# A change to a kernel

A Trainium2 kernel in raw Bass. Each change is traced through the code before it is run; then its result is given, and at the end why.

## The inputs

From the reference program:

~~~python
kernel_name = 'mk_decoder_postln_d1_seqx_r8_9a57c4'
~~~

The reference program's inputs, by name, type and shape:

~~~text
x: float32 [2, 256, 512]
ctx_4096: float32 [2, 512, 512]
L0_attn_ln_w: float32 [512]
L0_attn_ln_b: float32 [512]
L0_attn_Wq: float32 [512, 512]
L0_attn_Wk: float32 [128, 512]
L0_attn_Wv: float32 [128, 512]
L0_attn_Wo: float32 [512, 512]
L0_xattn_x1_scale: float32 [1]
L0_xattn_x1_zp: float32 [1]
L0_xattn_x2_scale: float32 [1]
L0_xattn_x2_zp: float32 [1]
L0_ffn_gate_qweight: int32 [64, 1376]
L0_ffn_gate_scales: float32 [4, 1376]
L0_ffn_gate_qzeros: int32 [4, 172]
L0_ffn_gate_g_idx: int32 [512]
L0_ffn_up_qweight: int32 [64, 1376]
L0_ffn_up_scales: float32 [4, 1376]
L0_ffn_up_qzeros: int32 [4, 172]
L0_ffn_up_g_idx: int32 [512]
L0_ffn_down_qweight: int32 [172, 512]
L0_ffn_down_scales: float32 [10, 512]
L0_ffn_down_qzeros: int32 [10, 64]
L0_ffn_down_g_idx: int32 [1376]
~~~

## The kernel

This version passes the check below. Parts that the changes do not touch are left out, as marked.

~~~python
from contextlib import ExitStack
import concourse.bass as bass
from concourse import mybir
F32, BF16, FP16, I32 = mybir.dt.float32, mybir.dt.bfloat16, mybir.dt.float16, mybir.dt.int32
ALU, ACT, AX = mybir.AluOpType, mybir.ActivationFunctionType, mybir.AxisListType
P = 128
B, S, D = 2, 256, 512
TILES = B * S // P
TPB = S // P
DC = D // P
HEADS, KV, DH = 32, 8, 16
REP = HEADS // KV
QKC = (HEADS + KV) * DH // P
WQ, WK, WV = 0, HEADS * DH, (HEADS + KV) * DH
WALL = (HEADS + 2 * KV) * DH
HALF = P // 2
QKW = P + HALF
SET = 8
SETS = HEADS // SET
PAIRS = SET // 2
KROWS = 4 * DH + 2
INTER = 1376
FC = -(-INTER // P)
GU, GD = D // P, INTER // P
MAGIC = 12582912.0
QB = 127.0
LN_EPS = 1e-5
ACT_MIN = 1e-5
PIECES = [(0, 512), (512, 512), (1024, INTER - 1024)]
def fwidth(j):
    return min(P, INTER - j * P)
def down_rows(j):
    if j < 8:
        return j, 8
    if j < 10:
        return 1024 + (j - 8), 2
    return 1280, 1
def gather_units():
    return [("gu", (m, c, p)) for p in range(len(PIECES)) for m in (1, 0) for c in range(DC)] + \
           [("down", j) for j in range(FC)]
def post_steps(b):
    return [(k, b) for k in ("attn_max", "attn_round", "attn_T", "attn_proj", "attn_ln", "ln_round", "ln_T",
                             "ctx_mm", "ctx_ln", "x2_T")]
SLOTS = B * SETS * PAIRS
MAX_LEAD = 8
SPLIT_END_AT = 4
CTX_REST_AT = 12
GU_SLOTS = 16
POST_FIRST, POST_END = 2, 8
DOWN_FIRST = 4
FFN_FIRST, FFN_EARLY = 8, 8
FILL = (1, 1, 0, 2, 1, 1, 1, 1, 1, 2)
DOWN_EARLY = 1
DOWN_CUTS = [(0, 4), (4, 8), (8, FC)]
def spread(steps, first, last):
    return [(first + n * (last - first) // len(steps), step) for n, step in enumerate(steps)]
def make_plan():
    ctx = [("ctx_op", (b, part, k)) for b in range(B) for part in range(2) for k in range(4)]
    plan = [("const", 0), ("wsum", 0), ("ln1_stats", 0), ("ln1", 0), ("xqT", 0), ("xqT", 1), ("ln1_stats", 1),
            ("wscale", 0), ("ln1", 1)] + ctx[:3] + [("xqT", 2)] + ctx[3:4] + [("xqT", 3)] + ctx[4:10] + \
           [("weights", 0), ("rowscale", 0), ("rowscale", 1), ("indices", 0)]
    ctx = ctx[10:]
    between = [("v", t) for t in range(TILES)] + [("onehots", n) for n in range(3)]
    for b in range(B):
        for c in (QKC - 1, *range(QKC - 1)):
            plan += [("qk", (b, c))] + between[:1]
            between = between[1:]
            if (b, c) in ((1, QKC - 4), (1, QKC - 3), (1, QKC - 2)):
                plan += [("scale_power", c - (QKC - 4))] + ctx[:1]
                ctx = ctx[1:]
    plan += [("qk_end", 0)]
    plan += [("split", 0)] + ctx[:2] + [("ints", 0)]
    ctx = ctx[2:]
    maxima = [("max", (s, q, pair)) for s in range(B * SETS) for q in range(TPB) for pair in range(PAIRS)]
    def max_steps(first, last):
        out = []
        for kind, (s, q, pair) in maxima[first:last]:
            out.append((kind, (s, q, pair)))
            if (q, pair) == (0, 0) and s >= 1:
                out.append(("maxT", s - 1))
            if pair == PAIRS - 1:
                out.append(("max_end", (s, q)))
        if first < len(maxima) <= last:
            out.append(("maxT", B * SETS - 1))
        return out
    extra = {z: [] for z in range(SLOTS + 1)}
    gather = gather_units()
    gu, down = gather[:6 * 4], gather[6 * 4:]
    half = SLOTS // B
    for z, step in spread(gu, 0, GU_SLOTS) + spread(post_steps(0), half + POST_FIRST, half + POST_END) + \
            spread(down, max(GU_SLOTS, half + DOWN_FIRST), SLOTS):
        extra[z].append(step)
    ffn = [("ffn", (0, j)) for j in range(FC)]
    for z, step in spread(ffn[:FFN_EARLY], half + FFN_FIRST, SLOTS):
        extra[z].append(step)
    ffn = ffn[FFN_EARLY:]
    lead = max_steps(0, 2 * MAX_LEAD)
    for n, step in enumerate(lead):
        plan += [step]
        if n == SPLIT_END_AT:
            plan += [("split_end", 0)]
        elif n == CTX_REST_AT:
            plan += ctx
    for z in range(SLOTS):
        ms = max_steps(2 * (z + MAX_LEAD), 2 * (z + MAX_LEAD) + 2)
        st, e, values = [("st", (z // 2, z % 2))], [x for x in extra[z] if x[0] != "ffn"], []
        if z % 2 == 0 and z >= 2:
            values += [("pv", z // 2 - 1)]
# ... lines 109 to 119 left out
    fill = ffn[:]
    for u in range(TPB):
        fill += [("down_mm", (0, u, c)) for c in range(3)] + [("down_out", (0, u))]
    for n, step in enumerate(post):
        plan += [step] + fill[:FILL[n]]
        fill = fill[FILL[n]:]
# ... lines 126 to 133 left out
    for step in plan:
        if step[0] in ("gu", "down"):
            out += late + [("pre", step)]
            late = [step]
        elif step[0] in ("max", "norm", "attn_max", "attn_proj", "ctx_mm"):
            out += [step] + late
            late = []
        elif step[0] in ("st", "ffn", "down_mm"):
# ... lines 142 to 146 left out
def decoder_layer(nc, x, ctx, wT, woT, ln_w, ln_b, qscal, gidx, sc_all, zq_all, qg, qu, qd, cst, shifts, out):
    plan = make_plan()
    with ExitStack() as stack:
        def sb(name, shape, dt):
            return stack.enter_context(nc.sbuf_tensor(name, shape, dt))
        def sem(name):
            return stack.enter_context(nc.semaphore(name))
# ... lines 154 to 157 left out
        region_a = sb("region_a", [P, FC * 2 * S], F32)
        w_raw = region_a[:, 0:DC * WALL].rearrange("p (c n) -> p c n", c=DC)
# ... lines 160 to 168 left out
                           for n in range(2))
        wo_q = sb("wo_q", [P, DC, D], BF16)
        qk_stack = sb("qk_stack", [P, B, HEADS + KV, S], FP16)
        w_f32 = region_a[:, FC * 2 * S - 2 * D - 128:FC * 2 * S - 128].rearrange("p (a n) -> p a n", a=2)
        w_down = [region_a[:, FC * S + j * D:FC * S + (j + 1) * D] for j in range(DOWN_EARLY)] + \
                 [qk_stack[:, :, :, :].rearrange("p b h t -> p (b h t)")[:, 2 * j * D:2 * (j + 1) * D].bitcast(F32)
                  for j in range(FC - DOWN_EARLY)]
        probs = sb("probs", [P, 2, PAIRS * 2 * S], F32)
# ... lines 177 to 213 left out
        row_s = sb("row_s", [P, TILES, 4], F32)
# ... lines 215 to 221 left out
        ones = probs_flat[:, 2 * D - P:2 * D]
        diag = probs_flat[:, 0:TILES * P].rearrange("p (u t) -> p u t", u=TILES)
        w_abs = probs_flat[:, DC * D:2 * DC * D].rearrange("p (c n) -> p c n", c=DC)
        def w_halves(m, c, piece):
            n0, nn = PIECES[piece]
            both = w_gu[:, m, c, n0:n0 + nn].bitcast(FP16)
            return both[:, 0:nn], both[:, nn:2 * nn]
        def tmp16(u):
            return tmp[:, u, 0, 0:D // 2].bitcast(BF16)
# ... lines 231 to 234 left out
        inv_n = small[:, 4:8]
        wsum = small[:, 8:12]
        wmean = small[:, 12:16]
        wscale = small[:, 16:20]
# ... lines 239 to 248 left out
        st_bank = stack.enter_context(nc.psum_tensor("st_bank", [P, 4, 512], F32))
        dve_bank = [stack.enter_context(nc.psum_tensor(f"dve_bank{i}", [P, 512], F32)) for i in range(2)]
        pv_bank = stack.enter_context(nc.psum_tensor("pv_bank", [P, 512], F32))
        act_bank = stack.enter_context(nc.psum_tensor("act_bank", [P, 512], F32))
        in_x, in_w, in_wo = [sem(f"in_x{b}") for b in range(B)], sem("in_w"), sem("in_wo")
# ... lines 254 to 256 left out
        dve_step = sem("dve_step")
        pool_step = sem("pool_step")
        pair_full, pair_free = sem("pair_full"), [sem(f"pair_free{a}") for a in range(2)]
        bank_full, bank_free = sem("bank_full"), sem("bank_free")
        abank_full, abank_done = sem("abank_full"), sem("abank_done")
        wsum_ready, wscale_ready, w_scaled = sem("wsum_ready"), sem("wscale_ready"), sem("w_scaled")
        w_ready = sem("w_ready")
        const_ready = sem("const_ready")
        var_ready, rstd_ready = sem("var_ready"), sem("rstd_ready")
        norm_ready, scaled_ready = sem("norm_ready"), sem("scaled_ready")
        diag_ready, vscale_ready = sem("diag_ready"), sem("vscale_ready")
        rowq_ready = sem("rowq_ready")
        halves_ready = sem("halves_ready")
        scratch_ready = [[sem(f"scratch_ready{b}_{g}") for g in range(3)] for b in range(B)]
# ... lines 271 to 290 left out
        scratch = nc.dram_tensor("qk_scratch", [B, QKC, 2, P, S], FP16, kind="Internal").ap()
        units = gather_units()
        qk_steps = [i for kind, i in plan if kind == "qk"]
        st_items, n = {}, 0
        for kind, i in plan:
# ... lines 296 to 299 left out
        for kind, i in plan:
            if kind == "ffn":
                ffn_items[i] = n
            if kind in ("wscale", "rowscale", "qk", "ctx_sum", "max", "norm", "ffn") or \
                    (kind == "scale_power" and i >= 1) or (kind == "down_mm" and i[0] > 0 and i[2] == 0):
                n += 1
            if kind in ("attn_proj", "ctx_mm"):
                n += TPB
        def wait_taken(eng, item):
            eng.wait_ge(pair_free[item % 2], item // 2 + 1)
        def wait_exp(eng, n, part):
            wait_taken(eng, st_items["st", (n, part)])
        block = stack.enter_context(nc.Block())
        taken = {}
        n = 0
        for kind, i in plan:
# ... lines 316 to 319 left out
        def unit_size(unit):
            kind, i = unit
            return (P, PIECES[i[2]][1]) if kind == "gu" else (fwidth(i), D)
        class Ring:
            def __init__(self, slots):
                self.n, self.slots = 0, slots
            def fill(self, eng, free):
                if self.n >= self.slots:
                    eng.wait_ge(free, self.n - self.slots + 1)
                self.n += 1
                return (self.n - 1) % self.slots
            def take(self, eng, full):
                self.n += 1
                eng.wait_ge(full, self.n)
                return (self.n - 1) % self.slots
        class Pairs:
            def __init__(self):
                self.n = 0
            def fill(self, pe):
                if self.n >= 2:
                    pe.wait_ge(pair_free[self.n % 2], self.n // 2)
                self.n += 1
                return (self.n - 1) % 2
            def take(self, eng=None):
                self.n += 1
                if eng is not None:
                    eng.wait_ge(pair_full, self.n)
                return (self.n - 1) % 2
        @block.sync
        def _(sp):
            xt = x.rearrange("b (u p) d -> p (b u) d", p=P)
            sp.dma_start(state[:, 0:TPB, :], xt[:, 0:TPB, :]).then_inc(in_x[0], 16)
            sp.dma_start(gb[:, 0, :], ln_w.partition_broadcast(P)).then_inc(in_gb, 16)
            sp.dma_start(gb[:, 1, :], ln_b.partition_broadcast(P)).then_inc(in_gb, 16)
            sp.dma_start(ident[:, :], cst[:, 0:P]).then_inc(in_cst, 16)
            sp.dma_start(w_raw, wT).then_inc(in_w, 16)
            sp.dma_start(state[:, TPB:, :], xt[:, TPB:, :]).then_inc(in_x[1], 16)
            sp.dma_start(wo_raw, woT).then_inc(in_wo, 16)
            sp.dma_start(scal[:, :], qscal).then_inc(in_s, 16)
# ... lines 359 to 364 left out
            for kind, i in plan:
                if kind == "qk":
# ... lines 367 to 381 left out
                    if c == QKC - 2:
                        sp.wait_ge(scratch_ready[b][2], 16 * (QKC - 2))
                        for r, dst in rows:
                            sp.dma_start(dst[:, SET:HEADS, :].rearrange("d (c j) t -> d c (j t)", j=SET),
                                         scratch[b, 1:QKC - 1, r // 2].rearrange("c (d j) t -> d c (j t)", d=DH)).then_inc(stack_ready[b][1], 16)
                if kind == "weights":
                    for b in range(B):
                        sp.dma_start(ctx_raw[:, b, :, :], ctx[:, b, :, :]).then_inc(in_ctx[b], 16)
                if kind == "rowscale" and i == B - 1:
                    sp.wait_ge(w_ready, 2)
                    sp.dma_start(s_f32[0:96, :], sc_all).then_inc(in_sc, 16)
                    sp.dma_start(packed[0], qg).then_inc(in_q, 16)
                    sp.dma_start(packed[1], qu).then_inc(in_q, 16)
                    sp.dma_start(packed_down[:, :, :], qd).then_inc(in_qd, 16)
                if kind == "maxT":
                    s = i
                    sp.wait_ge(abank_done, taken["maxT", s, s])
                    b, h0 = s // SETS, SET * (s % SETS)
                    for a in range(2):
# ... lines 401 to 410 left out
        def _(pe):
            ring, aring, pairs = Ring(2), Ring(1), Pairs()
            rows = [0]
            def transpose_rows(k, t=None):
                if t is None:
                    rows[0] += 1
                    pe.wait_ge(rowq_ready, rows[0])
                else:
                    pe.wait_ge(x1_cast, t + 1)
                aring.fill(pe, abank_done)
                dst = act_bank[:, 0:D // 2].bitcast(BF16)
                src = tmp16(k)
                for c in range(DC):
                    last = pe.transpose(dst[:, c * P:(c + 1) * P], src[:, c * P:(c + 1) * P], ident16[:, :])
                last.then_inc(abank_full, 1)
            for kind, i in plan:
                if kind == "wscale":
                    pe.wait_ge(wsum_ready, 4)
                    k = ring.fill(pe, bank_free)
                    pe.matmul(dve_bank[k][:, 0:4], ones[:, :], wsum, start=True, stop=True).then_inc(bank_full, 1)
                if kind == "xqT":
                    if i == 0:
                        pe.wait_ge(const_ready, 1)
                    transpose_rows(i % TPB)
                if kind == "rowscale":
                    b = i
                    pe.wait_ge(diag_ready, b + 1)
                    k = ring.fill(pe, bank_free)
                    for u in range(TPB):
                        last = pe.matmul(dve_bank[k][:, u * P:(u + 1) * P], ones[:, :], diag[:, TPB * b + u, :], start=True, stop=True)
                    last.then_inc(bank_full, 1)
                if kind == "qk":
                    b, c = i
# ... lines 444 to 538 left out
                if kind == "pv":
                    n = i
                    s, kc = n // TPB, n % TPB
                    b, g0 = s // SETS, (SET * (s % SETS)) // REP
                    if n == 0:
                        pe.wait_ge(abank_done, taken["v", TILES - 1, TILES - 1])
                    if kc == 0 and s >= 1:
                        pe.wait_ge(oT_ready, s)
                    wait_exp(pe, n, 0)
# ... lines 548 to 638 left out
        def _(act):
            aring, pairs = Ring(1), Pairs()
            rows_scaled = [0]
            def scale_rows(src):
                for u in range(TPB):
                    rows_scaled[0] += 1
                    act.wait_ge(norm_ready, rows_scaled[0])
                    act.activation(tmp[:, u, 1, :], src(u), ACT.Copy, scale=amax[:, u, 2:3]).then_inc(scaled_ready, 1)
            def evacuate_rows(t):
                aring.take(act, abank_full)
                act.activation(rowT[:, :, t * P:(t + 1) * P],
                               act_bank[:, 0:D // 2].bitcast(BF16).rearrange("p (c t) -> p c t", c=DC),
                               ACT.Copy).then_inc(abank_done, 1)
            def cast(n):
                kk, nn = unit_size(units[n])
                act.wait_ge(unpacked, n + 1)
                if n >= 2:
                    wait_taken(act, st_items[units[n - 2]])
                act.activation(nib16[0:kk, n % 2, 0:nn], nibbles[0:kk, n % 2, 0:nn], ACT.Copy).then_inc(nib_ready, 1)
            for j in range(SET):
                act.dma_start(trig[j::SET, :, :].rearrange("d a t -> d (a t)"), cst[0:DH, P:P + 2 * S]).then_inc(in_trig, 16)
            for kind, i in plan:
                if kind == "wsum":
                    act.wait_ge(in_w, 16)
                    for n, (a, e) in enumerate(((WQ, WK), (WK, WV), (WV, WALL))):
                        act.activation(w_abs[:, :, 0:e - a], w_raw[:, :, a:e], ACT.Abs,
                                       accum_out=wsum[:, n:n + 1]).then_inc(wsum_ready, 1)
                        act.wait_ge(wsum_ready, n + 1)
                    act.wait_ge(in_wo, 16)
                    act.activation(w_abs[:, :, :], wo_raw, ACT.Abs, accum_out=wsum[:, 3:4]).then_inc(wsum_ready, 1)
                if kind == "wscale":
                    act.wait_ge(wscale_ready, 1)
                    turned = w_turn.rearrange("p (k c d j) -> p k c j d", k=DC, c=QKC, j=SET)
                    raw = w_raw[:, :, 0:WV].rearrange("p k (c j d) -> p k c j d", c=QKC, j=SET)
                    for kc in range(DC):
                        act.activation(turned[:, kc, 0:QKC - 1, :, :], raw[:, kc, 0:QKC - 1, :, :], ACT.Copy, scale=wscale[:, 0:1])
                    act.activation(turned[:, :, QKC - 1, :, :], raw[:, :, QKC - 1, :, :], ACT.Copy, scale=wscale[:, 1:2])
                    act.activation(w_raw[:, :, WV:WALL], w_raw[:, :, WV:WALL], ACT.Copy, scale=wscale[:, 2:3]).then_inc(w_scaled, 1)
                    act.activation(wo_raw, wo_raw, ACT.Copy, scale=wscale[:, 3:4]).then_inc(w_scaled, 1)
                if kind == "xqT":
                    evacuate_rows(i)
                if kind == "qk":
# ... lines 681 to 684 left out
                if kind == "v":
                    aring.take(act, abank_full)
                    act.wait_ge(vscale_ready, i // TPB + 1)
                    act.wait_ge(v_cleared, 1)
                    act.activation(v_rows[:, i, :, 0:DH], act_bank[:, 0:P].rearrange("p (g d) -> p g d", g=KV),
                                   ACT.Copy, scale=row_s[:, i, 1:2]).then_inc(abank_done, 1)
                if kind == "ctx_op":
                    b, part, k = i
                    raw, quantised = (m[:, b, 2 * part:2 * part + 2, :] for m in (ctx_raw, ctx_q))
                    if k == 0:
                        act.wait_ge(in_ctx[b], 16)
                        act.wait_ge(const_ready, 2)
                    else:
                        act.wait_ge(ctx_step, 3 * (2 * b + part) + k)
                    if k == 0:
# ... lines 700 to 794 left out
        def _(pool):
            n = 0
            steps = [0]
            def done(ins):
                steps[0] += 1
                ins.then_inc(pool_step, 1)
                pool.wait_ge(pool_step, steps[0])
            done(pool.memset(v_rows[:, :, :, :], 0.0))
            pool.memset(v_rows[:, :, :, DH:DH + 1], 1.0).then_inc(v_cleared, 1)
            pool.wait_ge(v_cleared, 1)
            pool.memset(qk_stack[4 * DH:KROWS, :, HEADS:, :], -1.0).then_inc(rows_cleared, 1)
            pool.wait_ge(rows_cleared, 1)
            pool.wait_ge(const_ready, 1)
            for kind, i in plan:
                if kind in ("ln1_stats", "attn_proj", "ctx_mm", "down_out"):
                    for t in [TPB * i[0] + i[1]] if kind == "down_out" else range(TPB * i, TPB * i + TPB):
                        n += 1
                        pool.wait_ge(var_ready, n)
                        pool.tensor_tensor(rstd[:, t:t + 1], mv[:, t, 2:3], half_neg, ALU.pow).then_inc(rstd_ready, 1)
                        pool.wait_ge(rstd_ready, n)
                if kind == "pre" and units.index(i) >= 1 and units[units.index(i) - 1][0] == "gu":
                    k = units.index(i) - 1
                    high, low = w_halves(*units[k][1])
                    pool.wait_ge(high_w, k + 1)
                    pool.tensor_tensor(low, w_f32[:, k % 2, 0:unit_size(units[k])[1]], high, ALU.subtract).then_inc(low_w, 1)
                    pool.wait_ge(low_w, k + 1)
                if kind == "indices":
                    pool.wait_ge(in_s, 80)
                    f = gixf
                    done(pool.tensor_copy(f[:, 0, :], gix[:, :]))
                    gu_cols, d_cols = slice(0, 2 * DC), slice(2 * DC, 19)
                    for cols, g in ((gu_cols, GU), (d_cols, GD)):
                        done(pool.tensor_scalar(f[:, 1, cols], f[:, 0, cols], 0.0, float(g), ALU.is_lt, ALU.mult))
                    done(pool.tensor_tensor(f[:, 2, :], f[:, 0, :], f[:, 1, :], ALU.add))
                    for cols, g in ((gu_cols, GU), (d_cols, GD)):
                        done(pool.tensor_scalar(f[:, 0, cols], f[:, 2, cols], 0.0, float(g - 1), ALU.max, ALU.min))
                    for k in range(19):
                        done(pool.tensor_scalar(onehotT[:, k, :], rowcode[:, 0 if k < DC else 1 if k < 2 * DC else 2, :],
                                                f[:, 0, k:k + 1], None, ALU.is_equal))
                    pool.sem_inc(onehotT_ready, 1)
                    done(pool.memset(s_rows[96:P, :].bitcast(F32), 0.0))
                    done(pool.memset(z_rows[0:96, :].bitcast(F32), 0.0))
                if kind == "split":
                    pool.wait_ge(s_split, 2)
                    pool.tensor_tensor(s_rest[0:96, :], s_f32[0:96, :], s_part[0:96, :], ALU.subtract).then_inc(s_rest_ready, 1)
                    pool.wait_ge(s_rest_ready, 1)
                if kind == "ints":
                    pool.wait_ge(z_ints_ready, 1)
                    z = z_int[96:P, :, :]
                    for dst, src in ((z_rows[96:P, 0:1024].rearrange("p (v i) -> p v i", v=8), z[:, :, 0:128]),
                                     (z_rows[96:P, 1024:1280].rearrange("p (c i r) -> p r c i", c=2, r=4),
                                      z[:, :, 128:160].rearrange("p (r c) i -> p r c i", c=2)),
                                     (z_rows[96:P, 1280:INTER].rearrange("p (i v) -> p v i", v=8), z[:, :, 160:172])):
                        done(pool.tensor_scalar(dst, src, -1.0, -1.0, ALU.mult, ALU.add))
                    pool.sem_inc(z_ready, 1)
                if kind == "split_end":
                    pool.wait_ge(s_split, 4)
                    pool.tensor_tensor(s_rows[64:96, :], s_rest[64:96, :], s_part[64:96, :], ALU.subtract).then_inc(srows_ready, 1)
                    pool.wait_ge(srows_ready, 1)
        @block.vector
        def _(dve):
            ring = Ring(2)
            steps, lns, scaled = [0], [0], [0]
            def link(*instructions):
                for ins in instructions:
                    steps[0] += 1
                    ins.then_inc(dve_step, 1)
                dve.wait_ge(dve_step, steps[0])
            def statistics(tiles):
                link(*[dve.bn_stats(stats[:, t, 0:6], state[:, t, :]) for t in tiles])
                link(*[dve.bn_aggr(mv[:, t, 0:2], stats[:, t, 0:6]) for t in tiles])
                for t in tiles:
                    dve.tensor_scalar(mv[:, t, 2:3], mv[:, t, 1:2], LN_EPS, None, ALU.add).then_inc(var_ready, 1)
                lns[0] += len(tiles)
            def normalise(tiles):
                dve.wait_ge(rstd_ready, lns[0])
                link(*[dve.tensor_scalar(state[:, t, :], state[:, t, :], mv[:, t, 0:1], rstd[:, t:t + 1],
                                         ALU.subtract, ALU.mult) for t in tiles])
            def unpack(n):
                kind, i = units[n]
                kk, nn = unit_size(units[n])
                if kind == "gu":
                    m, c, piece = i
                    n0 = PIECES[piece][0]
                    src, amount = packed[m][:, n0:n0 + nn], shift[:, c:c + 1]
                else:
                    part = 0 if i < 8 else 1 if i < 10 else 2
                    if i == 0:
                        dve.wait_ge(in_qd, 16)
                    src, amount = packed_down[0:kk, part, :], shift[0:kk, DC + i:DC + i + 1]
                dve.tensor_scalar(nibbles[0:kk, n % 2, 0:nn], src, amount, 15, ALU.logical_shift_right,
                                  ALU.bitwise_and).then_inc(unpacked, 1)
            def quantise_rows(tiles, src):
                link(*[dve.tensor_reduce(amax[:, u, 0:1], src(u), AX.X, ALU.max, apply_absolute_value=True) for u in range(TPB)])
                link(*[dve.tensor_scalar(row_s[:, t, 0:1], amax[:, u, 0:1], ACT_MIN, 1.0 / QB, ALU.max, ALU.mult)
                       for u, t in enumerate(tiles)])
            for kind, i in plan:
                if kind == "const":
                    link(dve.memset(magic, MAGIC), dve.memset(half_neg, -0.5), dve.memset(top, MAGIC + 255.0),
                         dve.memset(unmagic, -(MAGIC + 128.0)), dve.memset(mid, 127.0),
                         dve.memset(ones[:, :], 1.0), dve.memset(ones16[:, :], 1.0),
                         dve.memset(inv_n[:, 0:1], 1.0 / (HEADS * DH * D)), dve.memset(inv_n[:, 1:3], 1.0 / (KV * DH * D)),
                         dve.memset(inv_n[:, 3:4], 1.0 / (D * D)))
                    dve.wait_ge(in_cst, 16)
                    link(dve.tensor_copy(ident16[:, :], ident[:, :]), dve.tensor_copy(identh[:, :], ident[:, :]))
                    dve.sem_inc(const_ready, 1)
                if kind == "wscale":
                    k = ring.take(dve, bank_full)
                    link(dve.tensor_tensor(wmean, dve_bank[k][:, 0:4], inv_n, ALU.mult))
                    dve.tensor_scalar(wmean, wmean, 1e-5, None, ALU.max).then_inc(bank_free, 1)
                    dve.wait_ge(bank_free, 1)
                    dve.reciprocal(wscale, wmean).then_inc(wscale_ready, 1)
                    link(dve.tensor_scalar(k_fold, wmean[:, 1:2], float(DH) ** -0.5, None, ALU.mult))
                    dve.wait_ge(in_s, 80)
                    link(dve.reciprocal(inv_s[:, 0:1], scal[:, 0:1]), dve.reciprocal(inv_s[:, 1:2], scal[:, 2:3]),
                         dve.tensor_scalar(off1, scal[:, 1:2], -1.0, 128.0, ALU.mult, ALU.add),
                         dve.tensor_scalar(off2, scal[:, 3:4], -1.0, 128.0, ALU.mult, ALU.add),
                         dve.tensor_tensor(ss, scal[:, 0:1], scal[:, 2:3], ALU.mult))
                    link(dve.tensor_tensor(ss_off1, ss, off1, ALU.mult), dve.tensor_tensor(ss_off2, ss, off2, ALU.mult))
                    dve.scalar_tensor_tensor(out=ss_off12, in0=ss_off1, scalar=float(D), in1=off2,
                                             op0=ALU.mult, op1=ALU.mult).then_inc(const_ready, 1)
                if kind == "weights":
                    for b in range(B):
                        link(*[dve.tensor_tensor(row_s[:, t, 1:2], row_s[:, t, 0:1], wmean[:, 2:3], ALU.mult)
                               for t in range(TPB * b, TPB * b + TPB)])
                        dve.sem_inc(vscale_ready, 1)
                    dve.wait_ge(w_scaled, 1)
                    qk, raw_v = w_qk[:, :, 0:P], w_raw[:, :, WV:WALL]
                    link(dve.tensor_scalar(qk, w_turn.rearrange("p (k n) -> p k n", n=P), MAGIC, MAGIC, ALU.add, ALU.subtract),
                         dve.tensor_scalar(w_v, raw_v, MAGIC, MAGIC, ALU.add, ALU.subtract))
                    link(dve.tensor_scalar(qk, qk, 1.0, -1.0, ALU.min, ALU.max), dve.tensor_scalar(w_v, w_v, 1.0, -1.0, ALU.min, ALU.max))
                    link(dve.tensor_copy(w_qk[:, :, P:QKW], w_qk[:, :, 0:HALF]))
                    dve.sem_inc(w_ready, 1)
                    dve.wait_ge(w_scaled, 2)
                    link(dve.tensor_scalar(wo_q[:, :, :], wo_raw, MAGIC, MAGIC, ALU.add, ALU.subtract))
                    dve.tensor_scalar(wo_q[:, :, :], wo_q[:, :, :], 1.0, -1.0, ALU.min, ALU.max).then_inc(w_ready, 1)
                if kind == "ln1_stats":
                    dve.wait_ge(in_x[i], 16)
                    statistics(range(TPB * i, TPB * i + TPB))
                if kind == "ln1":
                    b = i
                    tiles = range(TPB * b, TPB * b + TPB)
                    dve.wait_ge(in_gb, 32)
                    if b >= 1:
                        dve.wait_ge(abank_done, taken["xqT", TPB * b - 1, TPB * b - 1])
                    link(*[dve.scalar_tensor_tensor(out=tmp[:, u, 1, :], in0=state[:, t, :], scalar=mv[:, t, 0:1],
                                                    in1=gb[:, 0, :], op0=ALU.subtract, op1=ALU.mult)
                           for u, t in enumerate(tiles)])
                    dve.wait_ge(rstd_ready, lns[0])
                    link(*[dve.scalar_tensor_tensor(out=tmp[:, u, 0, :], in0=tmp[:, u, 1, :], scalar=rstd[:, t:t + 1],
                                                    in1=gb[:, 1, :], op0=ALU.mult, op1=ALU.add) for u, t in enumerate(tiles)])
                    quantise_rows(tiles, lambda u: tmp[:, u, 0, :])
                    for u, t in enumerate(tiles):
                        link(dve.reciprocal(amax[:, u, 2:3], row_s[:, t, 0:1]))
                    link(*[dve.tensor_scalar(tmp[:, u, 1, :], tmp[:, u, 0, :], amax[:, u, 2:3], None, ALU.mult) for u in range(TPB)])
                    for u in range(TPB):
                        dve.tensor_scalar(tmp16(u), tmp[:, u, 1, :], MAGIC, MAGIC, ALU.add, ALU.subtract).then_inc(rowq_ready, 1)
                    link(*[dve.tensor_scalar(diag[:, t, :], ident[:, :], row_s[:, t, 0:1], None, ALU.mult)
                           for u, t in enumerate(tiles)])
                    dve.sem_inc(diag_ready, 1)
                if kind == "rowscale":
                    b = i
                    k = ring.take(dve, bank_full)
                    dve.wait_ge(in_trig, 16 * SET)
                    link(dve.tensor_tensor(trig_s[:, b, 0, :], trig[:, 0, :], dve_bank[k][:, 0:S], ALU.mult),
                         dve.tensor_tensor(trig_s[:, b, 1, :], trig[:, 1, :], dve_bank[k][:, 0:S], ALU.mult))
                    dve.sem_inc(bank_free, 1)
                if kind in ("qk", "qk_end"):
                    n = qk_steps.index(i) if kind == "qk" else len(qk_steps)
                    if kind == "qk":
                        b, c = i
                        k = ring.take(dve, bank_full)
                        fold = k_fold if c == QKC - 1 else wmean[:, 0:1]
                        rot = tmp[:, n % 2, 0, :]
                        dve.scalar_tensor_tensor(out=rot, in0=dve_bank[k][:, :], scalar=fold,
                                                 in1=trig_s[:, b, :, :].rearrange("p a t -> p (a t)"),
                                                 op0=ALU.mult, op1=ALU.mult).then_inc(bank_free, 1)
                    if n >= 1:
                        b, c = qk_steps[n - 1]
                        dve.wait_ge(high_ready, n)
                        dve.tensor_tensor(qk_halves[b][:, c, 1, :], tmp[:, (n - 1) % 2, 1, 0:S], qk_halves[b][:, c, 0, :],
                                          ALU.subtract).then_inc(halves_ready, 1)
                    if kind == "qk":
                        dve.wait_ge(bank_free, ring.n)
                        if n >= 2:
                            dve.wait_ge(halves_ready, n - 1)
                        dve.tensor_tensor(tmp[:, n % 2, 1, 0:S], rot[:, 0:S], rot[:, S:2 * S], ALU.add).then_inc(turned_ready, 1)
                if kind == "scale_power" and i == 0:
# ... lines 983 to 1002 left out
                if kind == "ctx_sum":
# ... lines 1004 to 1006 left out
                    k = ring.take(dve, bank_full)
                    dve.tensor_scalar(corr[:, b, :], dve_bank[k][:, :], ss_off1, ss_off12, ALU.mult, ALU.add).then_inc(bank_free, 1)
                if kind == "ints":
                    dve.wait_ge(in_sc, 32)
# ... lines 1011 to 1013 left out
                if kind == "split_end":
                    dve.wait_ge(in_q, 32)
                    unpack(0)
                    unpack(1)
                    for b in range(B):
                        for g, count in enumerate((1, 1, QKC - 2)):
                            dve.wait_ge(scratch_ready[b][g], 16 * count)
                    dve.wait_ge(abank_done, taken["onehots", 2, 2])
                if kind == "max":
                    s, q, pair = i
                    k = ring.take(dve, bank_full)
                    dve.tensor_reduce(mrow[:, q, 0, 2 * pair:2 * pair + 2],
                                      dve_bank[k][:, :].rearrange("p (e k) -> p e k", e=2), AX.X, ALU.max).then_inc(bank_free, 1)
                if kind == "max_end":
                    s, q = i
# ... lines 1029 to 1143 left out
def kernel(**inputs):
# ... lines 1145 to 1148 left out
    def pack(m):
        return np.ascontiguousarray(m.reshape(-1, P, m.shape[1]).transpose(1, 0, 2))
# ... lines 1151 to 1206 left out
    args = [nc.dram_tensor(n, v.shape, mybir.dt.from_np(v.dtype), kind="ExternalInput").ap() for n, v in arrays.items()]
    out = nc.dram_tensor("out", (B, S, D), F32, kind="ExternalOutput").ap()
# ... lines 1209 to 1212 left out
~~~

## The check

Each version is built for the chip and then run in the instruction-level simulator with its race detector on. The run must end, and the outputs must be finite and agree with the reference within bounds. A version can fail by a data race, a semaphore race, a deadlock, NaN or inf, wrong values, a read of memory that it has not written, or a refusal by the build. The simulator fills memory that was never written with NaN and refuses most reads of bytes that still belong to an earlier tile. The race detector takes semaphore waits and drains, with what follows from them, as order. Queue order serves between TensorE's matmuls and transposes, except in the row-tile case below; on another engine it does not order a compute instruction's write after an earlier compute instruction's read, whatever the distance. It also counts as data races, when nothing orders them, two engines on one PSUM bank and 32-partition quadrant, reads included; two matmuls from different row tiles of one tiling mode into one bank and quadrant; and two Pool instructions in which different Q7 cores both read or both write the same 16 partitions, the cores being counted from each operand's start partition. A wait on an engine's compute instruction covers its earlier compute instructions. Most reads of SBUF or PSUM bytes last written under another tensor's name are refused, padding included.

## Change 1, to the kernel above

~~~diff
--- before.py
+++ after.py
@@ -42,35 +42,27 @@
     return [(k, b) for k in ("attn_max", "attn_round", "attn_T", "attn_proj", "attn_ln", "ln_round", "ln_T",
                              "ctx_mm", "ctx_ln", "x2_T")]
 SLOTS = B * SETS * PAIRS
-MAX_LEAD = 8
-SPLIT_END_AT = 4
-CTX_REST_AT = 12
 GU_SLOTS = 16
-POST_FIRST, POST_END = 2, 8
-DOWN_FIRST = 4
-FFN_FIRST, FFN_EARLY = 8, 8
-FILL = (1, 1, 0, 2, 1, 1, 1, 1, 1, 2)
 DOWN_EARLY = 1
 DOWN_CUTS = [(0, 4), (4, 8), (8, FC)]
+LEAD = 6
+QK_SPAN = (0, 6)
+GU_SPANS = ((2, 14), (14, 20), (20, 24))
+DOWN_SPAN = (24, 32)
+POST_SPAN = (18, 26)
+FFN_SPAN = (26, 32)
+FFN_EARLY = 8
+FILL = (1, 1, 0, 2, 1, 1, 1, 1, 1, 2)
+CTX_SPAN = (0, 8)
+SPLIT_AT = 0
 def spread(steps, first, last):
     return [(first + n * (last - first) // len(steps), step) for n, step in enumerate(steps)]
 def make_plan():
     ctx = [("ctx_op", (b, part, k)) for b in range(B) for part in range(2) for k in range(4)]
-    plan = [("const", 0), ("wsum", 0), ("ln1_stats", 0), ("ln1", 0), ("xqT", 0), ("xqT", 1), ("ln1_stats", 1),
-            ("wscale", 0), ("ln1", 1)] + ctx[:3] + [("xqT", 2)] + ctx[3:4] + [("xqT", 3)] + ctx[4:10] + \
-           [("weights", 0), ("rowscale", 0), ("rowscale", 1), ("indices", 0)]
-    ctx = ctx[10:]
-    between = [("v", t) for t in range(TILES)] + [("onehots", n) for n in range(3)]
-    for b in range(B):
-        for c in (QKC - 1, *range(QKC - 1)):
-            plan += [("qk", (b, c))] + between[:1]
-            between = between[1:]
-            if (b, c) in ((1, QKC - 4), (1, QKC - 3), (1, QKC - 2)):
-                plan += [("scale_power", c - (QKC - 4))] + ctx[:1]
-                ctx = ctx[1:]
-    plan += [("qk_end", 0)]
-    plan += [("split", 0)] + ctx[:2] + [("ints", 0)]
-    ctx = ctx[2:]
+    plan = [("const", 0), ("ln1_stats", 0), ("idents", 0), ("wsum", 0), ("ln1", 0), ("wscale", 0), ("ln1_q", 0), ("xqT", 0), ("xqT", 1),
+            ("rowscale", 0), ("ln1_stats", 1), ("weights", 0), ("indices", 0), ("qk", (0, QKC - 1)), ("wo_sum", 0), ("qk", (0, 0)),
+            ("wo_scale", 0), ("v", 0), ("scalars", 0), ("qk", (0, 1)), ("v", 1), ("wo", 0), ("qk", (0, 2)), ("qk", (0, 3)), ("qk_end", 0),
+            ]
     maxima = [("max", (s, q, pair)) for s in range(B * SETS) for q in range(TPB) for pair in range(PAIRS)]
     def max_steps(first, last):
         out = []
@@ -83,26 +75,31 @@
         if first < len(maxima) <= last:
             out.append(("maxT", B * SETS - 1))
         return out
-    extra = {z: [] for z in range(SLOTS + 1)}
-    gather = gather_units()
-    gu, down = gather[:6 * 4], gather[6 * 4:]
-    half = SLOTS // B
-    for z, step in spread(gu, 0, GU_SLOTS) + spread(post_steps(0), half + POST_FIRST, half + POST_END) + \
-            spread(down, max(GU_SLOTS, half + DOWN_FIRST), SLOTS):
-        extra[z].append(step)
-    ffn = [("ffn", (0, j)) for j in range(FC)]
-    for z, step in spread(ffn[:FFN_EARLY], half + FFN_FIRST, SLOTS):
-        extra[z].append(step)
-    ffn = ffn[FFN_EARLY:]
-    lead = max_steps(0, 2 * MAX_LEAD)
+    ln1 = [("ln1", 1), ("ln1_q", 1), ("xqT", 2), ("xqT", 3), ("rowscale", 1)]
+    rest = [("scale_power", 0), ("onehots", 0), ("scale_power", 1), ("onehots", 1), ("scale_power", 2), ("onehots", 2), ("split", 0), ("ints", 0), ("v", 2), ("v", 3)]
+    lead = max_steps(0, 2 * LEAD)
+    plan += ln1 + rest[:8]
+    ctx_now = 4
     for n, step in enumerate(lead):
         plan += [step]
-        if n == SPLIT_END_AT:
-            plan += [("split_end", 0)]
-        elif n == CTX_REST_AT:
-            plan += ctx
+        if n < ctx_now:
+            plan += ctx[:1]
+            ctx = ctx[1:]
+    plan += [("split_end", 0)]
+    extra = {z: [] for z in range(SLOTS + 1)}
+    half = SLOTS // B
+    gather = gather_units()
+    steps = spread([("qk", (1, c)) for c in (QKC - 1, *range(QKC - 1))] + [("qk_end", 1)] + rest[8:], *QK_SPAN) + spread(ctx, *CTX_SPAN)
+    for p, span in enumerate(GU_SPANS):
+        steps += spread(gather[8 * p:8 * p + 8], *span)
+    steps += spread(gather[24:], *DOWN_SPAN) + spread(post_steps(0), *POST_SPAN)
+    ffn = [("ffn", (0, j)) for j in range(FC)]
+    steps += spread(ffn[:FFN_EARLY], *FFN_SPAN)
+    ffn = ffn[FFN_EARLY:]
+    for z, step in steps:
+        extra[z].append(step)
     for z in range(SLOTS):
-        ms = max_steps(2 * (z + MAX_LEAD), 2 * (z + MAX_LEAD) + 2)
+        ms = max_steps(2 * (z + LEAD), 2 * (z + LEAD) + 2)
         st, e, values = [("st", (z // 2, z % 2))], [x for x in extra[z] if x[0] != "ffn"], []
         if z % 2 == 0 and z >= 2:
             values += [("pv", z // 2 - 1)]
@@ -169,8 +166,8 @@
                            for n in range(2))
         wo_q = sb("wo_q", [P, DC, D], BF16)
         qk_stack = sb("qk_stack", [P, B, HEADS + KV, S], FP16)
-        w_f32 = region_a[:, FC * 2 * S - 2 * D - 128:FC * 2 * S - 128].rearrange("p (a n) -> p a n", a=2)
-        w_down = [region_a[:, FC * S + j * D:FC * S + (j + 1) * D] for j in range(DOWN_EARLY)] + \
+        w_f32 = region_a[:, FC * S:FC * S + 2 * D].rearrange("p (a n) -> p a n", a=2)
+        w_down = [region_a[:, FC * S + (j + 2) * D:FC * S + (j + 3) * D] for j in range(DOWN_EARLY)] + \
                  [qk_stack[:, :, :, :].rearrange("p b h t -> p (b h t)")[:, 2 * j * D:2 * (j + 1) * D].bitcast(F32)
                   for j in range(FC - DOWN_EARLY)]
         probs = sb("probs", [P, 2, PAIRS * 2 * S], F32)
@@ -300,7 +297,7 @@
         for kind, i in plan:
             if kind == "ffn":
                 ffn_items[i] = n
-            if kind in ("wscale", "rowscale", "qk", "ctx_sum", "max", "norm", "ffn") or \
+            if kind in ("wscale", "wo_scale", "rowscale", "qk", "ctx_sum", "max", "norm", "ffn") or \
                     (kind == "scale_power" and i >= 1) or (kind == "down_mm" and i[0] > 0 and i[2] == 0):
                 n += 1
             if kind in ("attn_proj", "ctx_mm"):
@@ -349,10 +346,10 @@
         def _(sp):
             xt = x.rearrange("b (u p) d -> p (b u) d", p=P)
             sp.dma_start(state[:, 0:TPB, :], xt[:, 0:TPB, :]).then_inc(in_x[0], 16)
+            sp.dma_start(w_raw, wT).then_inc(in_w, 16)
             sp.dma_start(gb[:, 0, :], ln_w.partition_broadcast(P)).then_inc(in_gb, 16)
             sp.dma_start(gb[:, 1, :], ln_b.partition_broadcast(P)).then_inc(in_gb, 16)
             sp.dma_start(ident[:, :], cst[:, 0:P]).then_inc(in_cst, 16)
-            sp.dma_start(w_raw, wT).then_inc(in_w, 16)
             sp.dma_start(state[:, TPB:, :], xt[:, TPB:, :]).then_inc(in_x[1], 16)
             sp.dma_start(wo_raw, woT).then_inc(in_wo, 16)
             sp.dma_start(scal[:, :], qscal).then_inc(in_s, 16)
@@ -387,7 +384,7 @@
                 if kind == "weights":
                     for b in range(B):
                         sp.dma_start(ctx_raw[:, b, :, :], ctx[:, b, :, :]).then_inc(in_ctx[b], 16)
-                if kind == "rowscale" and i == B - 1:
+                if kind == "wo":
                     sp.wait_ge(w_ready, 2)
                     sp.dma_start(s_f32[0:96, :], sc_all).then_inc(in_sc, 16)
                     sp.dma_start(packed[0], qg).then_inc(in_q, 16)
@@ -425,12 +422,17 @@
                 last.then_inc(abank_full, 1)
             for kind, i in plan:
                 if kind == "wscale":
+                    pe.wait_ge(wsum_ready, 3)
+                    pe.wait_ge(const_ready, 1)
+                    k = ring.fill(pe, bank_free)
+                    pe.matmul(dve_bank[k][:, 0:3], ones[:, :], wsum[:, 0:3], start=True, stop=True).then_inc(bank_full, 1)
+                if kind == "wo_scale":
                     pe.wait_ge(wsum_ready, 4)
                     k = ring.fill(pe, bank_free)
-                    pe.matmul(dve_bank[k][:, 0:4], ones[:, :], wsum, start=True, stop=True).then_inc(bank_full, 1)
+                    pe.matmul(dve_bank[k][:, 0:1], ones[:, :], wsum[:, 3:4], start=True, stop=True).then_inc(bank_full, 1)
                 if kind == "xqT":
                     if i == 0:
-                        pe.wait_ge(const_ready, 1)
+                        pe.wait_ge(const_ready, 2)
                     transpose_rows(i % TPB)
                 if kind == "rowscale":
                     b = i
@@ -540,8 +542,8 @@
                     n = i
                     s, kc = n // TPB, n % TPB
                     b, g0 = s // SETS, (SET * (s % SETS)) // REP
-                    if n == 0:
-                        pe.wait_ge(abank_done, taken["v", TILES - 1, TILES - 1])
+                    if n % (SETS * TPB) == 0:
+                        pe.wait_ge(abank_done, taken["v", TPB * b + TPB - 1, TPB * b + TPB - 1])
                     if kc == 0 and s >= 1:
                         pe.wait_ge(oT_ready, s)
                     wait_exp(pe, n, 0)
@@ -664,6 +666,7 @@
                         act.activation(w_abs[:, :, 0:e - a], w_raw[:, :, a:e], ACT.Abs,
                                        accum_out=wsum[:, n:n + 1]).then_inc(wsum_ready, 1)
                         act.wait_ge(wsum_ready, n + 1)
+                if kind == "wo_sum":
                     act.wait_ge(in_wo, 16)
                     act.activation(w_abs[:, :, :], wo_raw, ACT.Abs, accum_out=wsum[:, 3:4]).then_inc(wsum_ready, 1)
                 if kind == "wscale":
@@ -674,6 +677,8 @@
                         act.activation(turned[:, kc, 0:QKC - 1, :, :], raw[:, kc, 0:QKC - 1, :, :], ACT.Copy, scale=wscale[:, 0:1])
                     act.activation(turned[:, :, QKC - 1, :, :], raw[:, :, QKC - 1, :, :], ACT.Copy, scale=wscale[:, 1:2])
                     act.activation(w_raw[:, :, WV:WALL], w_raw[:, :, WV:WALL], ACT.Copy, scale=wscale[:, 2:3]).then_inc(w_scaled, 1)
+                if kind == "wo_scale":
+                    act.wait_ge(wscale_ready, 2)
                     act.activation(wo_raw, wo_raw, ACT.Copy, scale=wscale[:, 3:4]).then_inc(w_scaled, 1)
                 if kind == "xqT":
                     evacuate_rows(i)
@@ -693,7 +698,7 @@
                     raw, quantised = (m[:, b, 2 * part:2 * part + 2, :] for m in (ctx_raw, ctx_q))
                     if k == 0:
                         act.wait_ge(in_ctx[b], 16)
-                        act.wait_ge(const_ready, 2)
+                        act.wait_ge(const_ready, 3)
                     else:
                         act.wait_ge(ctx_step, 3 * (2 * b + part) + k)
                     if k == 0:
@@ -888,6 +893,12 @@
                 link(*[dve.tensor_reduce(amax[:, u, 0:1], src(u), AX.X, ALU.max, apply_absolute_value=True) for u in range(TPB)])
                 link(*[dve.tensor_scalar(row_s[:, t, 0:1], amax[:, u, 0:1], ACT_MIN, 1.0 / QB, ALU.max, ALU.mult)
                        for u, t in enumerate(tiles)])
+            def mean_scale(a, e):
+                k = ring.take(dve, bank_full)
+                dve.tensor_tensor(wmean[:, a:e], dve_bank[k][:, 0:e - a], inv_n[:, a:e], ALU.mult).then_inc(bank_free, 1)
+                dve.wait_ge(bank_free, ring.n)
+                link(dve.tensor_scalar(wmean[:, a:e], wmean[:, a:e], 1e-5, None, ALU.max))
+                dve.reciprocal(wscale[:, a:e], wmean[:, a:e]).then_inc(wscale_ready, 1)
             for kind, i in plan:
                 if kind == "const":
                     link(dve.memset(magic, MAGIC), dve.memset(half_neg, -0.5), dve.memset(top, MAGIC + 255.0),
@@ -895,16 +906,17 @@
                          dve.memset(ones[:, :], 1.0), dve.memset(ones16[:, :], 1.0),
                          dve.memset(inv_n[:, 0:1], 1.0 / (HEADS * DH * D)), dve.memset(inv_n[:, 1:3], 1.0 / (KV * DH * D)),
                          dve.memset(inv_n[:, 3:4], 1.0 / (D * D)))
+                    dve.sem_inc(const_ready, 1)
+                if kind == "idents":
                     dve.wait_ge(in_cst, 16)
                     link(dve.tensor_copy(ident16[:, :], ident[:, :]), dve.tensor_copy(identh[:, :], ident[:, :]))
                     dve.sem_inc(const_ready, 1)
                 if kind == "wscale":
-                    k = ring.take(dve, bank_full)
-                    link(dve.tensor_tensor(wmean, dve_bank[k][:, 0:4], inv_n, ALU.mult))
-                    dve.tensor_scalar(wmean, wmean, 1e-5, None, ALU.max).then_inc(bank_free, 1)
-                    dve.wait_ge(bank_free, 1)
-                    dve.reciprocal(wscale, wmean).then_inc(wscale_ready, 1)
+                    mean_scale(0, 3)
                     link(dve.tensor_scalar(k_fold, wmean[:, 1:2], float(DH) ** -0.5, None, ALU.mult))
+                if kind == "wo_scale":
+                    mean_scale(3, 4)
+                if kind == "scalars":
                     dve.wait_ge(in_s, 80)
                     link(dve.reciprocal(inv_s[:, 0:1], scal[:, 0:1]), dve.reciprocal(inv_s[:, 1:2], scal[:, 2:3]),
                          dve.tensor_scalar(off1, scal[:, 1:2], -1.0, 128.0, ALU.mult, ALU.add),
@@ -914,10 +926,6 @@
                     dve.scalar_tensor_tensor(out=ss_off12, in0=ss_off1, scalar=float(D), in1=off2,
                                              op0=ALU.mult, op1=ALU.mult).then_inc(const_ready, 1)
                 if kind == "weights":
-                    for b in range(B):
-                        link(*[dve.tensor_tensor(row_s[:, t, 1:2], row_s[:, t, 0:1], wmean[:, 2:3], ALU.mult)
-                               for t in range(TPB * b, TPB * b + TPB)])
-                        dve.sem_inc(vscale_ready, 1)
                     dve.wait_ge(w_scaled, 1)
                     qk, raw_v = w_qk[:, :, 0:P], w_raw[:, :, WV:WALL]
                     link(dve.tensor_scalar(qk, w_turn.rearrange("p (k n) -> p k n", n=P), MAGIC, MAGIC, ALU.add, ALU.subtract),
@@ -925,6 +933,7 @@
                     link(dve.tensor_scalar(qk, qk, 1.0, -1.0, ALU.min, ALU.max), dve.tensor_scalar(w_v, w_v, 1.0, -1.0, ALU.min, ALU.max))
                     link(dve.tensor_copy(w_qk[:, :, P:QKW], w_qk[:, :, 0:HALF]))
                     dve.sem_inc(w_ready, 1)
+                if kind == "wo":
                     dve.wait_ge(w_scaled, 2)
                     link(dve.tensor_scalar(wo_q[:, :, :], wo_raw, MAGIC, MAGIC, ALU.add, ALU.subtract))
                     dve.tensor_scalar(wo_q[:, :, :], wo_q[:, :, :], 1.0, -1.0, ALU.min, ALU.max).then_inc(w_ready, 1)
@@ -937,6 +946,7 @@
                     dve.wait_ge(in_gb, 32)
                     if b >= 1:
                         dve.wait_ge(abank_done, taken["xqT", TPB * b - 1, TPB * b - 1])
+                        dve.wait_ge(halves_ready, QKC * b)
                     link(*[dve.scalar_tensor_tensor(out=tmp[:, u, 1, :], in0=state[:, t, :], scalar=mv[:, t, 0:1],
                                                     in1=gb[:, 0, :], op0=ALU.subtract, op1=ALU.mult)
                            for u, t in enumerate(tiles)])
@@ -946,6 +956,8 @@
                     quantise_rows(tiles, lambda u: tmp[:, u, 0, :])
                     for u, t in enumerate(tiles):
                         link(dve.reciprocal(amax[:, u, 2:3], row_s[:, t, 0:1]))
+                if kind == "ln1_q":
+                    tiles = range(TPB * i, TPB * i + TPB)
                     link(*[dve.tensor_scalar(tmp[:, u, 1, :], tmp[:, u, 0, :], amax[:, u, 2:3], None, ALU.mult) for u in range(TPB)])
                     for u in range(TPB):
                         dve.tensor_scalar(tmp16(u), tmp[:, u, 1, :], MAGIC, MAGIC, ALU.add, ALU.subtract).then_inc(rowq_ready, 1)
@@ -954,13 +966,16 @@
                     dve.sem_inc(diag_ready, 1)
                 if kind == "rowscale":
                     b = i
+                    link(*[dve.tensor_tensor(row_s[:, t, 1:2], row_s[:, t, 0:1], wmean[:, 2:3], ALU.mult)
+                           for t in range(TPB * b, TPB * b + TPB)])
+                    dve.sem_inc(vscale_ready, 1)
                     k = ring.take(dve, bank_full)
                     dve.wait_ge(in_trig, 16 * SET)
                     link(dve.tensor_tensor(trig_s[:, b, 0, :], trig[:, 0, :], dve_bank[k][:, 0:S], ALU.mult),
                          dve.tensor_tensor(trig_s[:, b, 1, :], trig[:, 1, :], dve_bank[k][:, 0:S], ALU.mult))
                     dve.sem_inc(bank_free, 1)
                 if kind in ("qk", "qk_end"):
-                    n = qk_steps.index(i) if kind == "qk" else len(qk_steps)
+                    n = qk_steps.index(i) if kind == "qk" else QKC * (i + 1)
                     if kind == "qk":
                         b, c = i
                         k = ring.take(dve, bank_full)
@@ -969,7 +984,7 @@
                         dve.scalar_tensor_tensor(out=rot, in0=dve_bank[k][:, :], scalar=fold,
                                                  in1=trig_s[:, b, :, :].rearrange("p a t -> p (a t)"),
                                                  op0=ALU.mult, op1=ALU.mult).then_inc(bank_free, 1)
-                    if n >= 1:
+                    if n >= 1 and (kind == "qk_end" or n % QKC > 0):
                         b, c = qk_steps[n - 1]
                         dve.wait_ge(high_ready, n)
                         dve.tensor_tensor(qk_halves[b][:, c, 1, :], tmp[:, (n - 1) % 2, 1, 0:S], qk_halves[b][:, c, 0, :],
@@ -1015,9 +1030,8 @@
                     dve.wait_ge(in_q, 32)
                     unpack(0)
                     unpack(1)
-                    for b in range(B):
-                        for g, count in enumerate((1, 1, QKC - 2)):
-                            dve.wait_ge(scratch_ready[b][g], 16 * count)
+                    for g, count in enumerate((1, 1, QKC - 2)):
+                        dve.wait_ge(scratch_ready[0][g], 16 * count)
                     dve.wait_ge(abank_done, taken["onehots", 2, 2])
                 if kind == "max":
                     s, q, pair = i
~~~

### Trace

1. Hunks in order.
- Constants and plan: b=0 projections run first, then ln1 of b=1, scale powers and onehots, 12 lead maxima and `split_end`. The b=1 `qk`/`v` steps, the rest of ctx, and gu/down/post/ffn are spread over the slots.
- `w_f32`/`w_down[0]`: moved inside `region_a`.
- Item count: `wo_scale` added.
- sync: the `w_raw` load is earlier; the s/packed loads are keyed on `wo`.
- PE: `wscale` split in two; xqT waits `const_ready` 2; the pv wait is per batch.
- ACT: `wo_sum` and `wo_scale` are steps of their own; ctx waits `const_ready` 3.
- DVE: `mean_scale`, `idents`, `scalars`, `wo`, `ln1_q`; row_s products in `rowscale`; a new `halves_ready` wait; `qk_end` per batch; `split_end` waits for batch 0's scratch only.

2. `const_ready`. DVE increments at `const` (1), `idents` (2), `scalars` (3). Does each reader see its data? PE `wscale` needs `ones`: waits 1. The transposes need `ident16`: wait 2. ctx needs `inv_s`: waits 3. Pool needs `half_neg`: waits 1. `diag` reads `ident` on DVE after its own `in_cst` wait. All increments come from one queue in that order. Closed.

3. Ring and `bank_free`. PE fills: wscale (slot 0), rowscale 0 (slot 1), qk(0,4) (slot 0, `bank_free` ≥ 1), wo_scale (slot 1, ≥ 2), qk(0,0) next. Plan order for qk(0,4), wo_sum, qk(0,0), wo_scale actually puts qk(0,0) third and wo_scale fourth, so the slots are qk(0,0)=1 and wo_scale=0. DVE takes in the same plan order, and `dve.wait_ge(bank_free, ring.n)` in `mean_scale` meets its own increment. The matmul output 0:1 matches `dve_bank[k][:, 0:e - a]` with a=3, e=4. The item counter gains `wo_scale`, so the ffn bank count still agrees.

4. wsum/wscale chain. ACT leaves the three sums with `wsum_ready` 3; PE waits 3; `wscale_ready` becomes 1; ACT scales Q, K and V; `w_scaled` 1. Then `wo_sum` raises `wsum_ready` to 4, PE runs, `wscale_ready` 2, ACT scales `wo_raw` in place, `w_scaled` 2. The in-place write follows the Abs read through PE and DVE. `link` follows the max on wmean before the reciprocal. `k_fold` reads linked wmean. Sound.

5. `w_abs` in `probs_flat[2048:4096]` is now written by `wo_sum` after `weights`. Could it hit `w_turn`, whose definition is left out? Even if they overlap, ACT's qk(0,4) step sits before `wo_sum`. Its lines are left out too, but DVE's `high_ready` wait means ACT consumes `turned_ready`, which DVE issues after the linked `weights` reads. The order is therefore there if ACT's qk step waits as its semaphores suggest.

6. `tmp` sharing. Does ln1 of b=1 overwrite live qk data? After `qk_end` 0 (n=5), DVE has issued five `halves_ready` increments. `dve.wait_ge(halves_ready, QKC * b)` waits 5, which also covers the earlier additions reading `rot`; ACT's reads of `tmp[..., 1, 0:S]` precede `high_ready` 5, already waited. In reverse, qk(1,4) has n=5 and writes `tmp[:, 1, 0, :]`, where `tmp16(1)` was read by transposes. `ring.take` waits on the qk matmul, and TensorE matmuls complete in program order, as the Trainium skill's TensorE page says, so the transposes are over.

7. qk halves indices. For n=5, `n % QKC > 0` is false, so no repeat of step 4; `qk_end` 0 already did it. n=6 waits `high_ready` 6 and writes entry 5, and so on; `qk_end` 1 has n=10 and writes entry 9. The n=5 wait `halves_ready` ≥ 4 is already satisfied. Ten increments in all, each once.

8. row_s and v. `row_s[:, t, 1:2]` is made in rowscale b, linked, then `vscale_ready` becomes b+1. `v` 0 and 1 follow rowscale 0, and v 2 and 3 fall in slots 4 and 5. pv n=0 waits v 1; n=8 (slot 18) waits v 3. Both matched.

9. `region_a`: 5632 words. `w_raw` holds 0..3072; new `w_f32` is 2816..3840; `w_down[0]` is 3840..4352. Overlap with `w_raw`: chunk 3 columns 512..768, the K and V parts. Their last readers are ACT's scaling and DVE's linked `weights`, long before slot 2. The aliases of the rest are left out. The remaining 2560 words equal two `qk_halves` of 5·2·256 FP16 (1280 words each); if they lie there, batch 0's is 3072..4352, and the `w_f32`/`w_down[0]` range ends exactly at 4352. That would explain why `split_end` now waits only `scratch_ready[0]`: batch 1's halves, still live through slot 3, would be 4352 onward, untouched. The old `w_f32` 4480..5504 lay in batch 1's part, hence the old wait on both.

10. Does `w_f32`/`w_down[0]` meet ffn values? The printed lines do not place them. The old `w_down[0]` began at FC*S = 2816, so the part below stays free for them; the new range is also above it.

11. qk_stack reuse. `w_down[1..10]` take 10·1024 FP16 = 10240, exactly batch 0's 40·256. Down starts at slot 24; batch 0's st ends at slot 15. Batch 1 loads do not collide.

12. Deadlock through the sync queue. It handles qk(1,2) in slot 2, probably waiting for halves that DVE makes in slot 3, with maxT(1) (maximum 16, slot 2) near it. Does anything before slot 3's qk need maxT(1)? Set 1's st begins at z=4. qk(1,3) and `qk_end` 1 both fall in slot 3. The first batch 1 maximum is index 32, slot 10. No cycle appears. `wo` on sync after qk(0,1) feeds only `scale_power` 0 and later.

13. ctx against gu. ctx runs in the lead and to slot 7; gu m=1 begins at slot 2 and m=0 at 2+4·12//8 = 8. Where `ctx_raw` lies is left out; should it share `w_gu`'s m=0 part, the spans just miss each other. Nothing printed conflicts.

14. Other moved reads. `gb` is now read in ln1 1 after the `wo` loads; whether `packed` or `s_f32` shares `gb` is not printed. PE's qk wait on xqT is also left out; if it asked for all four tiles, batch 0 would stall for ever, but the pv wait was rewritten per batch while that one was not, which suggests it already is per batch.

15. Weighing: every printed chain closes with a wait. The riskiest access is the moved `w_f32`. Hidden aliases (ctx_raw, packed) leave a data race as the main residual, a stalled qk wait second. The forecast is a pass.

Verdict before the run: it passes the check (chance of passing: 73 in 100).

### Result

The version passed the check.

## Why change 1 passed

A near version failed with a data race:

~~~text
RaceCondition: Single-core race (core 0)
READ(probs) without proper synchronization with prior op WRITE(probs) which is DVE instruction #6, but this READ is only synchronized with DVE instructions through #0.
Prior Instruction I-2601 : DVE Memset out=[dt.float32@probs_set+896:[[4096, 128], [1, 128]]] mode=Const constant=1065353216  update:S[dve_step]++1
Current Instruction I-158 :  PE Matmult wait:S[wsum_ready]>=3 out=[dt.float32@dve_bank0_set:[[512, 128], [1, 3]]] in=[dt.float32@small_set+8:[[64, 128], [1, 3]], dt.float32@probs_set+896:[[4096, 128], [1, 128]]] start_tensor_calc=True stop_tensor_calc=True tile_size=(128, 128) tile_position=(0, 0)  update:S[bank_full]++1
~~~

From that version to this one (the hunks that bear on the fault; 9 others are left out):

~~~diff
--- before.py
+++ after.py
@@ -427,4 +424,5 @@
                 if kind == "wscale":
                     pe.wait_ge(wsum_ready, 3)
+                    pe.wait_ge(const_ready, 1)
                     k = ring.fill(pe, bank_free)
                     pe.matmul(dve_bank[k][:, 0:3], ones[:, :], wsum[:, 0:3], start=True, stop=True).then_inc(bank_full, 1)
~~~

The easy break is the moved `wscale` matmul. Before the change, PE met `xqT` 0 with `pe.wait_ge(const_ready, 1)` ahead of `wscale`, so the order of `ones` came for free. The new plan puts `("wscale", 0)` before `("xqT", 0)`. That leaves `pe.wait_ge(wsum_ready, 3)`, which is raised by ACT. ACT's Abs passes wait on `in_w` and on one another, and nothing there depends on DVE.

The near version has exactly that. Its message names PE's Matmult with `wait:S[wsum_ready]>=3`, reading `probs_set+896`, and DVE's Memset, instruction #6. `ones` is `probs_flat[:, 2 * D - P:2 * D]`, columns 896 to 1023, and its memset is the sixth in `const`. PE is synchronized with DVE "only" through #0, that is, not at all.

The passing version adds `pe.wait_ge(const_ready, 1)`. DVE increments `const_ready` only after `link` has waited on `dve_step` for all the memsets, so the value 1 covers `ones`. The deciding rule is the check's: semaphore waits count as order. The overview page of the Trainium skill agrees that engines run in parallel and synchronize only through semaphores. On a chip the weight load and Abs passes may well give the memset time to finish; that is not run.

The trace in hindsight. The forecast was right. Step 2 decided it: "PE `wscale` needs `ones`: waits 1" is the order whose absence failed the near version. Step 15 instead called the moved `w_f32` the riskiest access.

Step 3 first puts wo_scale ahead of qk(0,0), in slot 1 with `bank_free` ≥ 2, which is false, and then corrects itself. The fills run wscale, rowscale 0, qk(0,4), qk(0,0), wo_scale, so the slots 1 and 0 it ends with are right. Its "third" and "fourth" are places in its list of four plan steps; as fills the two are fourth and fifth.

Steps 5, 9, 10, 12, 13 and 14 rest partly on left-out lines or guesses, such as the places of `w_turn`, `qk_halves`, `ctx_raw` and `packed`, and PE's qk wait. The pass shows no race or stall there in the simulator, but does not confirm the guessed layout.

To carry over. When a step is moved ahead of another on an engine's queue, list the waits that the overtaken step used to provide, and check that each constant the moved step reads still has a wait on its writer.
